# A change to a kernel

A Trainium2 kernel in raw Bass. Each change is traced through the code before it is run; then its result is given, and at the end why.

## The inputs

From the reference program:

~~~python
kernel_name = 'mk_gnn_ffn_d1_gnn_r8_e6b54f'
_drawn_inputs = setup_inputs
def setup_inputs(seed: int=0):
    np.random.seed(seed)
    _w = jnp.asarray
    def _rec_inputs():
        import jax
        import jax.numpy as jnp
        _gk = jax.random.key(seed)
        x = -0.0006008 + 1.001 * jax.random.normal(jax.random.fold_in(_gk, 1), (6250, 256), jnp.float32)
        src = jax.random.randint(jax.random.fold_in(_gk, 2), (100000,), 0, 6250, jnp.int32)
        dst = jax.random.randint(jax.random.fold_in(_gk, 3), (100000,), 0, 6250, jnp.int32)
        _o = jnp.argsort(dst, stable=True)
        src = src[_o]
        dst = dst[_o]
        return (x, src, dst)
    x, src, dst = _rec_inputs()
    def _L0_gnn_setup():
        import jax, jax.numpy as jnp
        import numpy as np
        N_NODES = 1250
        N_EDGES = 40000
        D_IN = 256
        D_OUT = 256
        key = jax.random.key(seed)
        k1, k2, k3, k4 = jax.random.split(key, 4)
        x = jax.random.normal(k1, (N_NODES, D_IN), dtype=jnp.float32)
        edge_index = jax.random.randint(k2, (2, N_EDGES), 0, N_NODES, dtype=jnp.int64)
        weight = jax.random.normal(k3, (2 * D_IN, D_OUT), dtype=jnp.float32) / np.sqrt(2 * D_IN)
        bias = jax.random.normal(k4, (D_OUT,), dtype=jnp.float32)
        return {'x': x, 'edge_index': edge_index, 'weight': weight, 'bias': bias}
    _L0_gnn_all = _L0_gnn_setup()
    _L0_gnn_in = {k: v for k, v in _L0_gnn_all.items() if k in ('weight', 'bias')}
    del _L0_gnn_all
    def _L0_ffn_setup():
        import math
        import jax, jax.numpy as jnp
        import numpy as np
        CAPACITY_FACTOR = 1.25
        key = jax.random.key(seed)
        ks = jax.random.split(key, 5)
        B, L, D, F, E = (8, 1024, 256, 1024, 8)
        h = jax.random.normal(ks[0], (B, L, D), dtype=jnp.float32)
        gate_w = jax.random.normal(ks[1], (D, E), dtype=jnp.float32) * 0.02
        gate_b = jnp.zeros((E,), dtype=jnp.float32)
        w1 = jax.random.normal(ks[2], (E, D, F), dtype=jnp.float32) * (1.0 / math.sqrt(D))
        b1 = jnp.zeros((E, F), dtype=jnp.float32)
        w2 = jax.random.normal(ks[3], (E, F, D), dtype=jnp.float32) * (1.0 / math.sqrt(F))
        b2 = jnp.zeros((E, D), dtype=jnp.float32)
        return {'h': h, 'gate_w': gate_w, 'gate_b': gate_b, 'w1': w1, 'b1': b1, 'w2': w2, 'b2': b2}
    _L0_ffn_all = _L0_ffn_setup()
    _L0_ffn_in = {k: v for k, v in _L0_ffn_all.items() if k in ('gate_w', 'gate_b', 'w1', 'b1', 'w2', 'b2')}
    del _L0_ffn_all
    return {'x': x, 'src': src, 'dst': dst, 'L0_gnn_weight': _L0_gnn_in['weight'], 'L0_gnn_bias': _L0_gnn_in['bias'], 'L0_ffn_gate_w': _L0_ffn_in['gate_w'], 'L0_ffn_gate_b': _L0_ffn_in['gate_b'], 'L0_ffn_w1': _L0_ffn_in['w1'], 'L0_ffn_b1': _L0_ffn_in['b1'], 'L0_ffn_w2': _L0_ffn_in['w2'], 'L0_ffn_b2': _L0_ffn_in['b2']}
def setup_inputs(seed=0):
    import zlib
    import numpy as np
    out = dict(_drawn_inputs(seed))
    spreads = {'L0_ffn_gate_b': (0.0, 0.1), 'L0_ffn_b1': (0.0, 0.8), 'L0_ffn_b2': (0.0, 0.8)}
    factors = {}
    for name, (base, spread) in spreads.items():
        noise = np.random.default_rng([zlib.crc32(name.encode()), seed]).standard_normal(out[name].shape)
        drawn = base * np.exp(spread * noise) if base else spread * noise
        out[name] = jnp.asarray(drawn.astype(out[name].dtype))
    for name, factor in factors.items():
        out[name] = (out[name] * factor).astype(out[name].dtype)
    return out
~~~

## The kernel

This version passes the check below. Parts that the changes do not touch are left out, as marked.

~~~python
import numpy as np
import concourse.bass as bass
from concourse import mybir
from contextlib import ExitStack
FP32 = mybir.dt.float32
BF16 = mybir.dt.bfloat16
I32 = mybir.dt.int32
I16 = mybir.dt.int16
ALU = mybir.AluOpType
ACT = mybir.ActivationFunctionType
AX = mybir.AxisListType.X
P = 128
N = 6250
D = 256
E_EDGES = 100000
NB = -(-N // P)
LAST = N - (NB - 1) * P
TQ = 4
QE = TQ * P
QH = 98
NQ = 2 * QH
QS = 4
# ... lines 23 to 30 left out
EX = 8
F = 1024
JF = F // P
KD = D // P
CAP = -(-5 * N // (4 * EX))
CH = -(-CAP // P)
SLOTS = CH * P
ROW = 260
C_OFF, C_RSTD, C_GATE, C_NODE = D, D + 1, D + 2, D + 3
EPS = 1e-5
AW = D + 1
TRIPS = NQ // QS
C0 = EX
TABW = 2 * TRIPS + 6
NSLOTS = 2 * TRIPS + EX * CH + 6
RV = EX + 1
DISP_ROWS = EX * SLOTS + P
FAR = 1 << 20
def gnn_moe_layer(nc, x, src, dst, gnn_w, gnn_b, gate_w, gate_b, w1, b1, w2, b2, out):
    ds = bass.ds
    xn_d = nc.dram_tensor("xn_d", (N, D), FP32, kind="Internal").ap()
    disp_d = nc.dram_tensor("disp_d", (DISP_ROWS, ROW), FP32, kind="Internal").ap()
    ctx = ExitStack()
    with ctx:
        def sb(name, shape, dt):
            return ctx.enter_context(nc.sbuf_tensor(name, shape, dt))
# ... lines 57 to 63 left out
        ring = sb("ring", [P, 2 * TQ, AW], FP32)
# ... lines 65 to 67 left out
        sel = sb("sel", [P, 2, TQ, P], FP32)
        ident = sb("ident", [P, P], FP32)
        tri = sb("tri", [P, P], BF16)
        ones = sb("ones", [P, P], BF16)
# ... lines 72 to 83 left out
        b1_t = sb("b1_t", [P, EX * JF], FP32)
        qtab = sb("qtab", [1, NQ + QS, 2], I16)
        ntab = sb("ntab", [1, TABW], I16)
        valid = sb("valid", [P, TABW], FP32)
        ctab = sb("ctab", [1, NSLOTS, 2], I16)
        ends = sb("ends", [1, 2], I16)
        last_f = sb("last_f", [1, 1], FP32)
        seen = sb("seen", [P, EX], FP32)
        taken = sb("taken", [1, EX], FP32)
        xb = sb("xb", [P, D], FP32)
        cat = sb("cat", [P, 2 * D], FP32)
        cat_t = sb("cat_t", [P, 2 * KD, P], FP32)
        row = sb("row", [P, ROW], FP32)
        slot = sb("slot", [P, 1], I32)
        left_i = sb("left_i", [1, EX], I32)
        sm = sb("sm", [P, 32], FP32)
        g8 = sb("g8", [P, 8, EX], FP32)
        hot = sb("hot", [P, EX], BF16)
        bn = sb("bn", [P, 6], FP32)
        xs = sb("xs", [P, ROW], FP32)
        ys = sb("ys", [P, ROW], FP32)
        b2_b = sb("b2_b", [P, D], FP32)
        hid = sb("hid", [P, F], FP32)
# ... lines 107 to 112 stand in the diff
            return flat[:, at:at + n]
        XW = XG * D
        xin = [carve(w1_flat, g * XW, XW) for g in range(NG)]
        at = NG * XW
        bn1 = carve(w1_flat, at, XG * 6)
# ... lines 118 to 133 left out
        ps_a = pb("ps_a", [P, 4, P])
        ps_b = pb("ps_b", [P, 512])
        ps_h = pb("ps_h", [P, F])
        ps_t = pb("ps_t", [P, JF, P])
# ... lines 138 to 144 left out
        sp_turn = sem("sp_turn")
# ... lines 146 to 154 left out
        fill_out = sem("fill_out")
# ... lines 156 to 164 left out
        idx_ready = sem("idx_ready")
        gathered = [sem(f"gathered{s}") for s in range(2 * TQ)]
        ring_free = sem("ring_free")
# ... lines 168 to 176 left out
        cat_ps = sem("cat_ps")
        catt_ready = sem("catt_ready")
        z_ready = sem("z_ready")
        norm_ready = sem("norm_ready")
        x1_ready = sem("x1_ready")
        var2_ready = sem("var2_ready")
        stat2_ready = sem("stat2_ready")
        deg_ready = sem("deg_ready")
        ln2_ready = sem("ln2_ready")
        xl_ready = sem("xl_ready")
        xl_ps = sem("xl_ps")
        xlt_ready = sem("xlt_ready")
        logit_ps = sem("logit_ps")
        logit_ready = sem("logit_ready")
        exp_ready = sem("exp_ready")
# ... lines 192 to 195 left out
        disp_out = sem("disp_out")
        code_ready = sem("code_ready")
        ends_ready = sem("ends_ready")
        xs_in = sem("xs_in")
        ys_in = sem("ys_in")
        xc_ready = sem("xc_ready")
        xc_ps = sem("xc_ps")
        xct_ready = sem("xct_ready")
        hid_ps = sem("hid_ps")
        hid_ready = sem("hid_ready")
        hidt_ps = sem("hidt_ps")
        hidt_ready = sem("hidt_ready")
# ... lines 208 to 212 left out
        def chunks(t):
            return t - (C0 - 1)
        @block.sync
        def _(sp):
# ... lines 217 to 244 left out
            def fill_block(i):
                sp.dma_start(disp_d[0:EX * SLOTS, :].rearrange("(e i p) c -> i p e c", p=P, i=CH)[ds(i, 1), :, :, :]
                             .rearrange("i p e c -> p (i e) c"),
                             hid[:, 0:ROW].rearrange("p (a c) -> p a c", a=1).to_broadcast((P, EX, ROW))
                             ).then_inc(fill_out, 16)
            sp.wait_ge(filler, 1)
            sp.dma_start(disp_d[EX * SLOTS:DISP_ROWS, :], hid[:, 0:ROW]).then_inc(x1_out, 16)
# ... lines 252 to 258 left out
            sp.sem_inc(sp_turn, 1)
# ... lines 260 to 270 left out
            blk, blk2 = sp.alloc_register("node_block"), sp.alloc_register("next_node_block")
            code = [sp.alloc_register(n) for n in ("chunk_row", "chunk_expert")]
            last, end, t_reg = (sp.alloc_register(n) for n in ("last_node_slot", "chunk_end", "slot"))
            def next_block(t, known):
                if known is None:
                    sp.load([blk2], ntab[0:1, ds(t, 1)])
                    return sp.snap(sp.snap(blk2, min_val=0, max_val=NB - 2) * P)
# ... lines 278 to 284 stand in the diff
                sp.sem_inc(sp_turn, 1)
                sp.load(code, ctab[0:1, ds(t, 1), :])
                sp.dma_start(xs[:, :], disp_d[ds(sp.snap(code[0], min_val=0, max_val=EX * SLOTS), P), :]
                             ).then_inc(xs_in, 16)
            def load_ys(t):
                sp.load(code, ctab[0:1, ds(t, 1), :])
                first = sp.snap(code[0], min_val=0, max_val=EX * SLOTS)
                e = sp.snap(code[1], min_val=0, max_val=EX - 1)
                if not isinstance(t, int):
                    sp.wait_ge(res_out, 16 * chunks(t))
                sp.dma_start(ys[:, :], disp_d[ds(first, P), :]).then_inc(ys_in, 16)
                sp.dma_start(b2_b[:, :], b2[ds(e, 1), :].to_broadcast((P, D))).then_inc(ys_in, 16)
# ... lines 297 to 303 stand in the diff
                    if known is None:
                        sp.load([blk], ntab[0:1, ds(t, 1)])
                    b = sp.snap(sp.snap(blk, min_val=0, max_val=NB - 2) * P) if known is None else known * P
                    sp.wait_ge(x1_ready, t + 1)
                    sp.dma_start(out[ds(b, rows), :], row[0:rows, 0:D]).then_inc(x1_out, 16)
                    if next_node:
                        load_node(t + 1, next_known, next_rows)
                if chunk:
                    sp.wait_ge(code_ready, chunks(t))
                    sp.wait_ge(xc_ready, chunks(t))
                    if prev:
                        sp.sem_inc(sp_turn, 1)
                        sp.wait_ge(disp_out, 16 * t)
                        sp.wait_ge(x1_out, 16 * t)
                    load_xs(t + 1)
                    load_ys(t)
            sp.wait_ge(qtab_ready, 2)
            sp.wait_ge(x1_out, 16)
            sp.sem_inc(sp_turn, 1)
# ... lines 323 to 330 stand in the diff
            sp.reg_mov(t_reg, TRIPS)
            with sp.While(lambda: sp.snap(t_reg) + 1 < sp.snap(last)):
                trip(sp.snap(t_reg, min_val=TRIPS, max_val=TABW - 4))
                sp.reg_add(t_reg, t_reg, 1)
            trip(sp.snap(t_reg, min_val=TRIPS, max_val=TABW - 4), next_known=NB - 1, next_rows=LAST)
            sp.reg_add(t_reg, t_reg, 1)
            trip(sp.snap(t_reg, min_val=TRIPS, max_val=TABW - 3), known=NB - 1, rows=LAST, next_node=False)
# ... lines 338 to 340 left out
            sp.wait_ge(disp_out, 16 * sp.snap(t_reg))
            sp.wait_ge(x1_out, 16 * sp.snap(t_reg))
            sp.wait_ge(ends_ready, 1)
            sp.sem_inc(sp_turn, 1)
# ... lines 345 to 348 left out
            sp.wait_ge(ys_in, 32 * (sp.snap(t_reg) - C0 + 1))
            sp.wait_ge(xs_in, 16 * (sp.snap(t_reg) - C0 + 1))
            sp.sem_inc(sp_turn, 1)
        @block.gpsimd
        def _(pool):
# ... lines 354 to 365 left out
            pool.memset(ring[:, :, D:AW], 1.0).then_inc(pool_step, 1)
# ... lines 367 to 381 left out
            pool.memset(hid[:, C_NODE:C_NODE + 1], float(FAR)).then_inc(filler, 1)
# ... lines 383 to 395 left out
            for view, dram in ((gb_sb[:, :], gnn_b.rearrange("(a n) -> a n", a=1).to_broadcast((P, D))),
                               (gateb_sb[:, :], gate_b.rearrange("(a n) -> a n", a=1).to_broadcast((P, EX))),
                               (gw_sb[:, :, :], gnn_w.rearrange("(k p) n -> p k n", p=P)),
                               (gatew_sb[:, :, :], gate_w.rearrange("(k p) n -> p k n", p=P))):
                pool.dma_start(view, dram).then_inc(const_in, 16)
# ... lines 401 to 411 stand in the diff
                    bass.IndirectOffsetOnAxis(ap=idx[:, k * TQ + j:k * TQ + j + 1], axis=0)
                ).then_inc(gathered[(k % 2) * TQ + j], 16)
            def dispatch(t, rows=P, fill=False):
                pool.wait_ge(x1_out, 16)
                if fill:
                    pool.sem_inc(pool_turn, 1)
                    pool.wait_ge(fill_out, 16 * (t + 1))
                    pool.sem_inc(pool_turn, 1)
# ... lines 420 to 426 stand in the diff
                pool.sem_inc(pool_turn, 1)
# ... lines 428 to 458 stand in the diff
        @block.scalar
        def _(act):
            def rsqrt_start(to, of, tmp, plus=0.0):
                act.activation(tmp, of, ACT.Ln, bias=plus)
                act.drain()
                return act.activation(to, tmp, ACT.Exp, scale=-0.5)
# ... lines 465 to 472 left out
            for m, to in enumerate((dst_t, src_t)):
                for h, ps in enumerate((ps_a, ps_t)):
                    act.wait_ge(edges_t, 2 * m + h + 1)
                    act.activation(to[:, h * QH:(h + 1) * QH, :].rearrange("p q j -> p j q"),
                                   ps[:, 0:TQ, 0:QH], ACT.Copy).then_inc(edges_copied, 1)
            act.wait_ge(edges_t, 5)
            act.activation(b1_t[:, :], ps_a[:, 0, 0:EX * JF], ACT.Copy).then_inc(edges_copied, 1)
            for g in range(NG):
                act.wait_ge(rstd_ready, g // 2 + 1)
                for b in range(XA):
                    c = g * XG + b
                    last = act.activation(xin[g][:, b * D:(b + 1) * D], xin[g][:, b * D:(b + 1) * D], ACT.Identity,
                                          scale=rstd1[:, c:c + 1], bias=off1[:, c:c + 1])
# ... lines 486 to 489 left out
            blk = act.alloc_register("node_block")
            code = [act.alloc_register(n) for n in ("chunk_row", "chunk_expert")]
            last, end, t_reg = (act.alloc_register(n) for n in ("last_node_slot", "chunk_end", "slot"))
            def prepare_node(t, known=None):
                act.wait_ge(xb_in, 16 * (t + 1))
                act.wait_ge(deg_ready, t + 1)
                act.activation(cat[:, 0:D], xb[:, :], ACT.Identity, scale=rstd1[:, ds(known, 1)],
# ... lines 497 to 503 stand in the diff
                    known = act.snap(blk, min_val=0, max_val=NB - 2)
                if prev:
                    act.wait_ge(xl_ps, t + 1)
# ... lines 507 to 553 stand in the diff
            with act.Fori(C0, TRIPS) as t:
                trip(t)
# ... lines 556 to 571 stand in the diff
            pe.sem_inc(ring_free, 2 * TQ)
            pe.sem_inc(xl_ps, 1)
            pe.sem_inc(y_ready, 1)
            pe.sem_inc(visit_done, 2)
            pe.wait_ge(consts, 1)
# ... lines 577 to 587 left out
            pe.transpose(ps_a[:, 0, 0:EX * JF], b1_r, ident[0:EX * JF, 0:EX * JF]).then_inc(edges_t, 1)
# ... lines 589 to 599 left out
            regs = [pe.alloc_register(f"quad_blocks{i}") for i in range(2 * QS)]
            next_regs = [pe.alloc_register(f"next_quad_blocks{i}") for i in range(2 * QS)]
            code = [pe.alloc_register(m) for m in ("chunk_row", "chunk_expert")]
            last, end, t_reg = (pe.alloc_register(m) for m in ("last_node_slot", "chunk_end", "slot"))
            pe.wait_ge(qtab_ready, 2)
            def visit(t, k, s, final, between=()):
# ... lines 606 to 619 stand in the diff
            def quad(t, k, between):
                pe.reg_mov(b, regs[2 * k])
                with pe.While(lambda: pe.snap(b) < pe.snap(regs[2 * k + 1])):
                    pe.wait_ge(sel_ready, pe.snap(n) + 1)
                    pe.wait_ge(acc_done, pe.snap(n) + 2)
                    visit(t, k, (k + 1) % 2, False)
                    pe.reg_add(n, n, 1)
                    pe.reg_add(b, b, 1)
                pe.wait_ge(sel_ready, pe.snap(n) + 1)
                pe.wait_ge(acc_done, pe.snap(n) + 1)
                visit(t, k, k % 2, True, between)
                pe.reg_add(n, n, 1)
            def trip(t, quads=True, node=True, prev=True, chunk=True, rows=P):
                c = chunks(t)
                expert = []
                def load_expert():
# ... lines 636 to 642 left out
                def cat_transposes():
# ... lines 644 to 646 left out
                    last_.then_inc(cat_ps, 1)
                def xc_transposes():
                    pe.wait_ge(xc_ready, c)
                    for k in range(KD):
                        last_ = pe.transpose(ps_t[:, k, :], hid[:, k * P:(k + 1) * P], ident[:, :])
                    last_.then_inc(xc_ps, 1)
                def linear(h):
                    if h == 0:
                        pe.wait_ge(catt_ready, t + 1)
# ... lines 656 to 658 left out
                    if h == 1:
                        last_.then_inc(z_ready, 1)
                def up(h):
                    if h == 0:
                        pe.wait_ge(xct_ready, c)
# ... lines 664 to 667 left out
                    last_.then_inc(hid_ps, 1)
                def hid_transposes(h):
                    pe.wait_ge(hid_ready, 2 * c - 1 + h)
                    for j in range(h * 4, h * 4 + 4):
                        last_ = pe.transpose(ps_t[:, j, :], hid[:, j * P:(j + 1) * P], ident[:, :])
                    last_.then_inc(hidt_ps, 1)
                def down(js):
                    for j in js:
# ... lines 676 to 679 left out
                        if j % 4 == 0:
                            pe.wait_ge(hidt_ready, 2 * c - 1 + j // 4)
# ... lines 682 to 685 left out
                def xl_transposes():
                    pe.wait_ge(xl_ready, t + 1)
                    for k in range(KD):
                        last_ = pe.transpose(ps_a[:, k, :], cat[:, D + k * P:D + (k + 1) * P], ident[:, :])
                    last_.then_inc(xl_ps, 1)
                def gate():
                    pe.wait_ge(xlt_ready, t + 1)
# ... lines 693 to 696 left out
                def counts():
# ... lines 698 to 703 left out
                def steps(*parts_):
                    def run():
                        for on, f, *args in parts_:
                            if on:
                                f(*args)
                    return run
                plan = [[steps((prev, gate), (chunk, load_expert)),
# ... lines 711 to 713 left out
                        [steps((node, linear, 0)),
                         steps((node, linear, 1)),
                         steps((chunk, up, 0)),
                         steps()],
                        [steps((prev, counts), (chunk, up, 1), (quads, load_quads)),
                         steps((chunk, hid_transposes, 0)),
                         steps((chunk, hid_transposes, 1)),
                         steps((chunk, down, (0, 1)))],
                        [steps((chunk, down, (2, 3))),
# ... lines 723 to 734 stand in the diff
            pe.wait_ge(weights_in, 16 * EX * (KD + JF // 4))
            with pe.Fori(C0, TRIPS) as t:
                trip(t)
            pe.load([last], ends[0:1, 0:1])
            pe.reg_mov(t_reg, TRIPS)
            with pe.While(lambda: pe.snap(t_reg) < pe.snap(last) + 1):
                trip(pe.snap(t_reg, min_val=0, max_val=TABW - 2), quads=False)
# ... lines 742 to 750 left out
        def _(dve):
# ... lines 752 to 755 left out
            dve.sem_inc(acc_done, 1)
            def edge_lists():
# ... lines 758 to 761 left out
                rows = dst_f[0:QH, :].rearrange("p (h e) -> p h e", h=2)
# ... lines 763 to 777 left out
            def slot_tables():
# ... lines 779 to 784 left out
                step = 1
# ... lines 786 to 798 left out
                step = 1
# ... lines 800 to 835 left out
            def rstds(first, groups):
# ... lines 837 to 847 left out
                dve.scalar_tensor_tensor(out=off1[:, lo:hi], in0=mean, scalar=-1.0, in1=rstd1[:, lo:hi],
                                         op0=ALU.mult, op1=ALU.mult).then_inc(rstd_ready, 1)
# ... lines 850 to 873 left out
            def quad_rows(q, k):
                dve.tensor_copy(idx[:, k * TQ:(k + 1) * TQ], src_t[:, ds(q, 1), :]).then_inc(idx_ready, 1)
            def select(q, s, b):
                dve.scalar_tensor_tensor(
# ... lines 878 to 881 left out
                    op0=ALU.add, op1=ALU.is_equal).then_inc(sel_ready, 1)
            def add(s, b):
                to = acc[:, ds(b * AW, AW)]
                dve.tensor_tensor(to, to, ps_q[s][:, 0:AW], ALU.add).then_inc(acc_done, 1)
# ... lines 886 to 896 left out
            blk = dve.alloc_register("node_block")
# ... lines 898 to 926 left out
            def prepare_node(t, known=None):
                c = block_of(t, known)
                dve.tensor_copy(sm[:, 26:27], node_id[:, ds(c, 1)])
                dve.tensor_scalar(sm[:, 21:22], acc[:, ds(c * AW + D, 1)], 1.0, None, ALU.max)
                dve.drain()
                dve.reciprocal(sm[:, 21:22], sm[:, 21:22]).then_inc(deg_ready, 1)
            def chains(*steps):
                steps = [list(c) for c in steps if c]
                for r in range(max([len(c) for c in steps], default=0)):
                    if r:
                        dve.drain()
                    for c in steps:
                        if r < len(c):
                            c[r]()
            def nothing():
                pass
            def finish_row(t):
                def s0():
# ... lines 945 to 948 left out
                def s1():
                    dve.tensor_tensor(g8[:, 6, :], g8[:, 6, :], hot[:, :], ALU.mult)
                    dve.tensor_tensor(seen[:, :], ps_b[:, D + EX:D + 2 * EX], seen[:, :], ALU.add)
                def s2():
                    dve.tensor_reduce(sm[:, 22:23], g8[:, 6, :], AX, ALU.max)
                def s3():
                    dve.tensor_scalar(sm[:, 23:24], sm[:, 22:23], float(CAP), float(EX * SLOTS), ALU.is_gt, ALU.mult)
                    dve.tensor_tensor(sm[:, 24:25], sm[:, 22:23], sm[:, 24:25], ALU.add)
                def s4():
                    dve.tensor_tensor(slot[:, :], sm[:, 23:24], sm[:, 24:25], ALU.add).then_inc(row_ready, 1)
                return [s0, s1, s2, s3, s4]
            def new_row(t):
                dve.wait_ge(norm_ready, t + 1)
                half_newton(sm[:, 0:1], sm[:, 2:3], sm[:, 3:4])
                dve.drain()
# ... lines 964 to 970 stand in the diff
                dve.drain().then_inc(xb_free, 1)
                dve.tensor_tensor(row[:, 0:D], row[:, 0:D], gb_sb[:, :], ALU.add).then_inc(x1_ready, 1)
                dve.drain()
                dve.bn_stats(bn[:, :], row[:, 0:D])
# ... lines 975 to 977 left out
                dve.tensor_scalar(sm[:, 10:11], sm[:, 9:10], EPS, None, ALU.add).then_inc(var2_ready, 1)
            def normalise_row(t):
                dve.wait_ge(ln2_ready, t + 1)
                half_newton(sm[:, 10:11], sm[:, 12:13], sm[:, 13:14])
                dve.tensor_scalar(sm[:, 14:15], sm[:, 8:9], sm[:, 12:13], -1.0, ALU.mult, ALU.mult)
                dve.drain()
# ... lines 984 to 989 stand in the diff
                    dve.tensor_tensor(g8[:, 0, :], ps_b[:, D + 2 * EX:D + 3 * EX], gateb_sb[:, :], ALU.add)
                def s1():
                    dve.tensor_reduce(sm[:, 16:17], g8[:, 0, :], AX, ALU.max, negate=True).then_inc(logit_ready, 1)
                def s2():
                    dve.wait_ge(exp_ready, t + 1)
                    dve.reciprocal(sm[:, 18:19], sm[:, 17:18])
# ... lines 996 to 1004 stand in the diff
                def s7():
                    dve.tensor_scalar(sm[:, 19:20], sm[:, 25:26], valid[:, ds(t, 1)], None, ALU.mult)
                def s8():
# ... lines 1008 to 1018 stand in the diff
                def s2():
                    dve.tensor_reduce(sm[0:1, 27:28], cand, AX, ALU.max)
                def s3():
                    dve.tensor_scalar(hit, rev[0:1, :], sm[0:1, 27:28], None, ALU.is_equal)
                    dve.tensor_scalar(sm[0:1, 28:29], sm[0:1, 27:28], 1.0, -1.0, ALU.max, ALU.mult)
                def s4():
                    dve.tensor_tensor(take, hit, taken[:, :], ALU.mult)
                    dve.tensor_scalar(ctab[0:1, ds(t + 1, 1), 1], sm[0:1, 28:29], float(EX), None, ALU.add)
                def s5():
                    dve.tensor_reduce(sm[0:1, 29:30], take, AX, ALU.max)
                    dve.scalar_tensor_tensor(out=taken[:, :], in0=hit, scalar=float(P), in1=taken[:, :],
                                             op0=ALU.mult, op1=ALU.add)
                def s6():
                    dve.scalar_tensor_tensor(out=sm[0:1, 30:31], in0=sm[0:1, 27:28], scalar=float(-SLOTS),
                                             in1=sm[0:1, 29:30], op0=ALU.mult, op1=ALU.add)
                def s7():
# ... lines 1035 to 1041 stand in the diff
                def s0():
                    if node:
                        dve.wait_ge(cat_ps, t + 1)
                    dve.wait_ge(y_ready, c)
                    dve.wait_ge(ys_in, 32 * c)
                    dve.tensor_tensor(y[:, :], ps_b[:, 0:D], b2_b[:, :], ALU.add).then_inc(y_read, 1)
                def s1():
                    dve.tensor_scalar(y[:, :], y[:, :], ys[:, C_GATE:C_GATE + 1], None, ALU.mult)
                def s2():
                    dve.tensor_scalar(lim, y[:, :], -1e4, 1e4, ALU.max, ALU.min)
                    dve.tensor_tensor(keep, y[:, :], y[:, :], ALU.is_equal)
                def s3():
                    dve.tensor_tensor(lim, lim, keep, ALU.mult)
                def s4():
                    dve.tensor_scalar(keep.bitcast(I32), y[:, :], 0.0, 0.0, ALU.mult, ALU.is_equal)
                def s5():
                    dve.copy_predicated(lim, keep.bitcast(I32), y[:, :])
                    dve.tensor_copy(node_i[:, :], ys[:, C_NODE:C_NODE + 1])
                def s6():
                    dve.tensor_tensor(ys[:, 0:D], lim, ys[:, 0:D], ALU.add)
                def s7():
                    dve.sem_inc(res_ready, 1)
                return [s0, s1, s2, s3, s4, s5, s6, s7]
            def trip(t, quads=True, node=True, prev=True, chunk=True, next_node=True, next_known=None):
                if quads:
                    dve.load(next_regs, qtab[0:1, ds(t * QS + QS, QS), :])
# ... lines 1068 to 1074 stand in the diff
                chains(result(t, node) if chunk else [],
                       ([nothing] if chunk else []) + finish_row(t) if prev else [])
                if quads:
                    add_last(t, 2)
                    select_quad(t, 3)
                    for now, then in zip(regs, next_regs):
                        dve.reg_mov(now, then)
                if node:
                    new_row(t)
                if quads:
                    add_last(t, 3)
                if node:
                    normalise_row(t)
                if quads:
                    select_quad(t + 1, 0)
                if node and next_node:
                    prepare_node(t + 1, next_known)
# ... lines 1092 to 1153 left out
~~~

## The check

Each version is built for the chip and then run in the instruction-level simulator with its race detector on. The run must end, and the outputs must be finite and agree with the reference within bounds. A version can fail by a data race, a semaphore race, a deadlock, NaN or inf, wrong values, a read of memory that it has not written, or a refusal by the build. The simulator fills memory that was never written with NaN and refuses most reads of bytes that still belong to an earlier tile. The race detector takes semaphore waits and drains, with what follows from them, as order. Queue order serves between TensorE's matmuls and transposes, except in the row-tile case below; on another engine it does not order a compute instruction's write after an earlier compute instruction's read, whatever the distance. It also counts as data races, when nothing orders them, two engines on one PSUM bank and 32-partition quadrant, reads included; two matmuls from different row tiles of one tiling mode into one bank and quadrant; and two Pool instructions in which different Q7 cores both read or both write the same 16 partitions, the cores being counted from each operand's start partition. A wait on an engine's compute instruction covers its earlier compute instructions. Most reads of SBUF or PSUM bytes last written under another tensor's name are refused, padding included.

## Change 1, to the kernel above

~~~diff
--- before.py
+++ after.py
@@ -107,6 +107,7 @@
         hid_t = sb("hid_t", [P, JF, P], FP32)
         xc_t = hid_t[:, 0:KD, :]
         node_i = sb("node_i", [P, 1], I32)
+        sent = sb("sent", [P, ROW], FP32)
         w1_flat = w1_sb[:, :, :].rearrange("p k f -> p (k f)")
         w2_flat = w2_sb[:, :, :].rearrange("p j f -> p (j f)")
         def carve(flat, at, n):
@@ -278,7 +279,7 @@
                 return known * P
             def load_node(t, known=None, rows=P):
                 b = next_block(t, known)
-                if not isinstance(t, int):
+                if not (isinstance(t, int) and t == 0):
                     sp.wait_ge(xb_free, t)
                 sp.dma_start(xb[0:rows, :], x[ds(b, rows), :]).then_inc(xb_in, 16)
             def load_xs(t):
@@ -297,7 +298,6 @@
             def trip(t, node=True, chunk=True, known=None, rows=P, next_known=None, next_rows=P, next_node=True,
                      weights=False, prev=True):
                 if weights:
-                    fill_block(t)
                     load_weights(t, 0)
                     load_weights(t, 1)
                 if node:
@@ -323,8 +323,13 @@
             load_node(0)
             load_xs(C0)
             load_ys(C0 - 1)
-            with sp.Fori(0, C0) as t:
+            fill_block(0)
+            with sp.Fori(0, C0 - 1) as t:
                 trip(t, chunk=False, weights=True)
+                sp.wait_ge(disp_out, 16 * (t + 1))
+                sp.sem_inc(sp_turn, 1)
+                fill_block(t + 1)
+            trip(C0 - 1, chunk=False, weights=True)
             with sp.Fori(C0, TRIPS) as t:
                 trip(t)
             sp.load([last], ends[0:1, 0:1])
@@ -401,11 +406,9 @@
             pool.wait_ge(xn_out, 16 * (NG + 2))
             last, end, t_reg = (pool.alloc_register(n) for n in ("last_node_slot", "chunk_end", "slot"))
             def gather(t, k, j):
-                turn = pool.snap(t * QS + (k + 1))
                 if j == 0:
-                    pool.wait_ge(idx_ready, turn)
-                free = pool.snap((t * QS + k) * TQ + j + 1)
-                pool.wait_ge(ring_free, free)
+                    pool.wait_ge(idx_ready, t * QS + (k + 1))
+                pool.wait_ge(ring_free, (t * QS + k) * TQ + j + 1)
                 pool.sem_inc(pool_turn, 1)
                 pool.indirect_dma_start(
                     ring[:, (k % 2) * TQ + j, 0:D], None, xn_d[:, :],
@@ -420,7 +423,7 @@
                 pool.wait_ge(row_ready, t + 1)
                 pool.sem_inc(pool_turn, 1)
                 pool.indirect_dma_start(
-                    disp_d[:, :], bass.IndirectOffsetOnAxis(ap=slot[0:rows, 0:1], axis=0), row[0:rows, :], None,
+                    disp_d[:, :], bass.IndirectOffsetOnAxis(ap=slot[0:rows, 0:1], axis=0), sent[0:rows, :], None,
                     bounds_check=EX * SLOTS - 1, oob_is_err=False).then_inc(disp_out, 16)
             def results(t):
                 pool.wait_ge(res_ready, chunks(t))
@@ -428,31 +431,40 @@
                 pool.indirect_dma_start(
                     out[:, :], bass.IndirectOffsetOnAxis(ap=node_i[:, 0:1], axis=0), ys[:, 0:D], None,
                     bounds_check=N - 1, oob_is_err=False).then_inc(res_out, 16)
-            def trip(t, quads=True, prev=True, chunk=True, rows=P):
-                for k in range(QS):
-                    for j in range(TQ):
-                        if quads:
-                            gather(t, k, j)
+            def quad(t, k):
+                for j in range(TQ):
+                    gather(t, k, j)
+            def scatters(t, prev=True, chunk=True, rows=P, fill=False):
                 if prev:
-                    dispatch(t, rows, fill=not chunk)
+                    dispatch(t, rows, fill)
                 if chunk:
                     results(t)
+            quad(0, 0)
             with pool.Fori(0, C0) as t:
-                trip(t, chunk=False)
-            with pool.Fori(C0, TRIPS) as t:
-                trip(t)
+                for k in range(1, QS):
+                    quad(t, k)
+                quad(t + 1, 0)
+                scatters(t, chunk=False, fill=True)
+            with pool.Fori(C0, TRIPS - 1) as t:
+                for k in range(1, QS):
+                    quad(t, k)
+                quad(t + 1, 0)
+                scatters(t)
+            for k in range(1, QS):
+                quad(TRIPS - 1, k)
+            scatters(TRIPS - 1)
             pool.load([last], ends[0:1, 0:1])
             pool.reg_mov(t_reg, TRIPS)
             with pool.While(lambda: pool.snap(t_reg) < pool.snap(last) + 1):
-                trip(pool.snap(t_reg), quads=False)
+                scatters(pool.snap(t_reg))
                 pool.reg_add(t_reg, t_reg, 1)
-            trip(pool.snap(t_reg), quads=False, rows=LAST)
+            scatters(pool.snap(t_reg), rows=LAST)
             pool.reg_add(t_reg, t_reg, 1)
             pool.wait_ge(ends_ready, 1)
             pool.sem_inc(pool_turn, 1)
             pool.load([end], ends[0:1, 1:2])
             with pool.While(lambda: pool.snap(t_reg) < pool.snap(end)):
-                trip(pool.snap(t_reg), quads=False, prev=False)
+                scatters(pool.snap(t_reg), prev=False)
                 pool.reg_add(t_reg, t_reg, 1)
             results(pool.snap(t_reg))
             pool.wait_ge(res_out, 16 * (pool.snap(t_reg) - C0 + 1))
@@ -497,7 +509,7 @@
                                bias=off1[:, ds(known, 1)])
                 act.activation(cat[:, D:2 * D], acc[:, ds(known * AW, D)], ACT.Identity, scale=sm[:, 21:22]
                                ).then_inc(cat_ready, 1)
-            def trip(t, node=True, prev=True, chunk=True, known=None):
+            def late_trip(t, node=True, prev=True, known=None):
                 c = chunks(t)
                 if node and known is None:
                     act.load([blk], ntab[0:1, ds(t, 1)])
@@ -507,47 +519,72 @@
                     act.activation(cat_t[:, 0:KD, :], ps_a[:, 0:KD, :], ACT.Copy).then_inc(xlt_ready, 1)
                 if node:
                     prepare_node(t, known)
-                if chunk:
-                    act.wait_ge(xs_in, 16 * c)
-                    act.activation(hid[:, 0:D], xs[:, 0:D], ACT.Identity, scale=xs[:, C_RSTD:C_RSTD + 1],
-                                   bias=xs[:, C_OFF:C_OFF + 1]).then_inc(xc_ready, 1)
-                    act.load(code, ctab[0:1, ds(t, 1), :])
-                    e = act.snap(code[1], min_val=0, max_val=EX - 1)
+                if prev:
+                    exponent(t)
                 if node:
                     act.wait_ge(cat_ps, t + 1)
                     act.activation(cat_t[:, :, :], ps_a[:, :, :], ACT.Copy).then_inc(catt_ready, 1)
+                chunk_rows(c)
+                act.load(code, ctab[0:1, ds(t, 1), :])
+                e = act.snap(code[1], min_val=0, max_val=EX - 1)
+                act.wait_ge(xc_ps, c)
+                act.activation(xc_t, ps_t[:, 0:KD, :], ACT.Copy).then_inc(xct_ready, 1)
+                if node:
+                    row_norm(t)
+                hidden(c, e)
+                if node:
+                    next_row(t)
+            def chunk_rows(c):
+                act.wait_ge(xs_in, 16 * c)
+                act.activation(hid[:, 0:D], xs[:, 0:D], ACT.Identity, scale=xs[:, C_RSTD:C_RSTD + 1],
+                               bias=xs[:, C_OFF:C_OFF + 1]).then_inc(xc_ready, 1)
+            def exponent(t):
+                act.wait_ge(logit_ready, t + 1)
+                act.activation(g8[:, 1, :], g8[:, 0, :], ACT.Exp, bias=sm[:, 16:17],
+                               accum_out=sm[:, 17:18]).then_inc(exp_ready, 1)
+            def row_norm(t):
+                act.wait_ge(z_ready, t + 1)
+                act.activation(hid_t[:, KD:2 * KD, :], ps_a[:, 0:KD, :], ACT.Square,
+                               accum_out=sm[:, 0:1])
+                act.drain()
+                rsqrt_start(sm[:, 2:3], sm[:, 0:1], sm[:, 1:2]).then_inc(norm_ready, 1)
+            def hidden(c, e):
+                for h in range(2):
+                    act.wait_ge(hid_ps, 2 * c - 1 + h)
+                    act.activation(hid[:, h * 512:(h + 1) * 512], ps_h[:, h * 512:(h + 1) * 512],
+                                   ACT.Copy).then_inc(hid_ready, 1)
+                for h in range(2):
+                    act.wait_ge(hidt_ps, 2 * c - 1 + h)
+                    for j in range(h * 4, h * 4 + 4):
+                        done = act.activation(hid_t[:, j, :], ps_t[:, j, :], ACT.Relu,
+                                              bias=b1_t[:, ds(e * JF + j, 1)])
+                    done.then_inc(hidt_ready, 1)
+            def next_row(t):
+                act.wait_ge(var2_ready, t + 1)
+                rsqrt_start(sm[:, 12:13], sm[:, 10:11], sm[:, 11:12]).then_inc(ln2_ready, 1)
+                act.wait_ge(stat2_ready, t + 1)
+                act.activation(cat[:, D:2 * D], row[:, 0:D], ACT.Identity, scale=row[:, C_RSTD:C_RSTD + 1],
+                               bias=row[:, C_OFF:C_OFF + 1]).then_inc(xl_ready, 1)
+            def trip(t, chunk=True):
+                c = chunks(t)
+                act.load([blk], ntab[0:1, ds(t, 1)])
+                act.wait_ge(xl_ps, t + 1)
+                act.activation(cat_t[:, 0:KD, :], ps_a[:, 0:KD, :], ACT.Copy).then_inc(xlt_ready, 1)
+                prepare_node(t, act.snap(blk, min_val=0, max_val=NB - 2))
+                if chunk:
+                    chunk_rows(c)
+                    act.load(code, ctab[0:1, ds(t, 1), :])
+                    e = act.snap(code[1], min_val=0, max_val=EX - 1)
+                act.wait_ge(cat_ps, t + 1)
+                act.activation(cat_t[:, :, :], ps_a[:, :, :], ACT.Copy).then_inc(catt_ready, 1)
                 if chunk:
                     act.wait_ge(xc_ps, c)
                     act.activation(xc_t, ps_t[:, 0:KD, :], ACT.Copy).then_inc(xct_ready, 1)
-                if prev:
-                    act.wait_ge(logit_ready, t + 1)
-                    act.activation(g8[:, 1, :], g8[:, 0, :], ACT.Exp, bias=sm[:, 16:17],
-                                   accum_out=sm[:, 17:18]).then_inc(exp_ready, 1)
-                if node:
-                    act.wait_ge(z_ready, t + 1)
-                    act.activation(hid_t[:, KD:2 * KD, :], ps_a[:, 0:KD, :], ACT.Square,
-                                   accum_out=sm[:, 0:1])
-                    act.drain()
-                    rsqrt_start(sm[:, 2:3], sm[:, 0:1], sm[:, 1:2]).then_inc(norm_ready, 1)
+                exponent(t)
+                row_norm(t)
                 if chunk:
-                    for h in range(2):
-                        act.wait_ge(hid_ps, 2 * c - 1 + h)
-                        act.activation(hid[:, h * 512:(h + 1) * 512], ps_h[:, h * 512:(h + 1) * 512],
-                                       ACT.Copy).then_inc(hid_ready, 1)
-                if chunk:
-                    for h in range(2):
-                        act.wait_ge(hidt_ps, 2 * c - 1 + h)
-                        for j in range(h * 4, h * 4 + 4):
-                            done = act.activation(hid_t[:, j, :], ps_t[:, j, :], ACT.Relu,
-                                                  bias=b1_t[:, ds(e * JF + j, 1)])
-                        done.then_inc(hidt_ready, 1)
-                if node:
-                    act.wait_ge(var2_ready, t + 1)
-                    rsqrt_start(sm[:, 12:13], sm[:, 10:11], sm[:, 11:12]).then_inc(ln2_ready, 1)
-                if node:
-                    act.wait_ge(stat2_ready, t + 1)
-                    act.activation(cat[:, D:2 * D], row[:, 0:D], ACT.Identity, scale=row[:, C_RSTD:C_RSTD + 1],
-                                   bias=row[:, C_OFF:C_OFF + 1]).then_inc(xl_ready, 1)
+                    hidden(c, e)
+                next_row(t)
             with act.Fori(0, C0) as t:
                 trip(t, chunk=False)
             act.wait_ge(fill_out, 16 * C0)
@@ -556,16 +593,16 @@
             act.load([last], ends[0:1, 0:1])
             act.reg_mov(t_reg, TRIPS)
             with act.While(lambda: act.snap(t_reg) < act.snap(last)):
-                trip(act.snap(t_reg, min_val=0, max_val=TABW - 3))
+                late_trip(act.snap(t_reg, min_val=0, max_val=TABW - 3))
                 act.reg_add(t_reg, t_reg, 1)
-            trip(act.snap(t_reg, min_val=0, max_val=TABW - 2), known=NB - 1)
+            late_trip(act.snap(t_reg, min_val=0, max_val=TABW - 2), known=NB - 1)
             act.reg_add(t_reg, t_reg, 1)
-            trip(act.snap(t_reg, min_val=0, max_val=TABW - 1), node=False)
+            late_trip(act.snap(t_reg, min_val=0, max_val=TABW - 1), node=False)
             act.reg_add(t_reg, t_reg, 1)
             act.wait_ge(ends_ready, 1)
             act.load([end], ends[0:1, 1:2])
             with act.While(lambda: act.snap(t_reg) < act.snap(end)):
-                trip(act.snap(t_reg, min_val=0, max_val=NSLOTS - 1), node=False, prev=False)
+                late_trip(act.snap(t_reg, min_val=0, max_val=NSLOTS - 1), node=False, prev=False)
                 act.reg_add(t_reg, t_reg, 1)
         @block.tensor
         def _(pe):
@@ -606,14 +643,14 @@
                 ps = ps_q[s]
                 for j in range(TQ):
                     pe.wait_ge(gathered[(k % 2) * TQ + j], 16 * (2 * t + k // 2 + 1))
-                    width = AW if j < TQ - 1 else D
-                    mm = pe.matmul(ps[:, 0:width], sel[:, s, j, :], ring[:, (k % 2) * TQ + j, 0:width],
+                    mm = pe.matmul(ps[:, 0:AW], sel[:, s, j, :], ring[:, (k % 2) * TQ + j, 0:AW],
                                    start=(j == 0), stop=(j == TQ - 1), skip_group_check=True)
                     if final:
                         mm.then_inc(ring_free, 1)
                     if j == TQ - 1:
-                        mm = pe.matmul(ps[:, D:AW], sel[:, s, j, :], ring[:, (k % 2) * TQ + j, D:AW],
-                                       start=False, stop=True, skip_group_check=True)
+                        if final:
+                            mm = pe.matmul(ps[:, AW + 1:AW + 2], ones[:, :], ones[:, 0:1], start=True, stop=True,
+                                           skip_group_check=True)
                         mm.then_inc(visit_done, 1)
                     if j < len(between):
                         between[j]()
@@ -723,12 +760,14 @@
                          steps((chunk, down, (4, 5))),
                          steps((chunk, down, (6, 7))),
                          steps((node, xl_transposes), (quads, turn_quads))]]
-                for k in range(QS):
-                    if quads:
+                if quads:
+                    for k in range(QS):
                         quad(t, k, plan[k])
-                    else:
-                        for step in plan[k]:
-                            step()
+                else:
+                    steps((prev, gate), (node, cat_transposes), (chunk, load_expert), (node, linear, 0),
+                          (node, linear, 1), (prev, counts), (chunk, xc_transposes), (chunk, up, 0), (chunk, up, 1),
+                          (chunk, hid_transposes, 0), (chunk, hid_transposes, 1), (chunk, down, (0, 1, 2, 3)),
+                          (node, xl_transposes), (chunk, down, (4, 5, 6, 7)))()
             pe.load(regs, qtab[0:1, 0:QS, :])
             with pe.Fori(0, C0) as t:
                 trip(t, chunk=False)
@@ -964,7 +1003,6 @@
                 dve.tensor_tensor(sm[:, 4:5], sm[:, 3:4], sm[:, 2:3], ALU.mult)
                 dve.drain()
                 dve.wait_ge(x1_out, 16 * (t + 1))
-                dve.wait_ge(disp_out, 16 * (t + 1))
                 dve.scalar_tensor_tensor(out=row[:, 0:D], in0=ps_a[:, 0:KD, :].rearrange("p k d -> p (k d)"), scalar=sm[:, 4:5], in1=xb[:, :],
                                          op0=ALU.mult, op1=ALU.add)
                 dve.tensor_copy(row[:, C_NODE:C_NODE + 1], sm[:, 26:27])
@@ -984,6 +1022,12 @@
                 dve.tensor_tensor(row[:, C_RSTD:C_RSTD + 1], sm[:, 13:14], sm[:, 12:13], ALU.mult)
                 dve.tensor_tensor(row[:, C_OFF:C_OFF + 1], sm[:, 13:14], sm[:, 14:15], ALU.mult)
                 dve.drain().then_inc(stat2_ready, 1)
+            def send_copy(t):
+                def copy():
+                    if not isinstance(t, int):
+                        dve.wait_ge(disp_out, 16 * t)
+                    dve.tensor_copy(sent[:, :], row[:, :])
+                return [nothing, copy]
             def route(t):
                 def s0():
                     dve.wait_ge(logit_ps, t + 1)
@@ -996,9 +1040,9 @@
                 def s3():
                     dve.tensor_scalar(g8[:, 2, :], g8[:, 1, :], sm[:, 18:19], None, ALU.mult)
                 def s4():
-                    dve.tensor_reduce(row[:, C_GATE:C_GATE + 1], g8[:, 2, :], AX, ALU.max)
+                    dve.tensor_reduce(sent[:, C_GATE:C_GATE + 1], g8[:, 2, :], AX, ALU.max)
                 def s5():
-                    dve.scalar_tensor_tensor(out=g8[:, 3, :], in0=g8[:, 2, :], scalar=row[:, C_GATE:C_GATE + 1],
+                    dve.scalar_tensor_tensor(out=g8[:, 3, :], in0=g8[:, 2, :], scalar=sent[:, C_GATE:C_GATE + 1],
                                              in1=rev9[:, :], op0=ALU.is_equal, op1=ALU.mult)
                 def s6():
                     dve.tensor_reduce(sm[:, 25:26], g8[:, 3, :], AX, ALU.max)
@@ -1008,11 +1052,15 @@
                     dve.tensor_scalar(hot[:, :], rev9[:, :], sm[:, 19:20], None, ALU.is_equal).then_inc(hot_ready, 1)
                 return [s0, s1, s2, s3, s4, s5, s6, s7, s8]
             def choose(t, whole=True):
-                lim, least = (float((CAP // P) * P), float(P)) if whole else (float(CAP), 1.0)
-                have, cand, hit, take = (g8[0:1, r, :] for r in (4, 5, 4, 7))
+                least = float(P) if whole else 1.0
+                have, cand, hit, take, full = (g8[0:1, r, :] for r in (4, 5, 4, 7, 7))
                 def s0():
-                    dve.scalar_tensor_tensor(out=have, in0=seen[0:1, :], scalar=lim, in1=taken[:, :],
+                    dve.scalar_tensor_tensor(out=have, in0=seen[0:1, :], scalar=float(CAP), in1=taken[:, :],
                                              op0=ALU.min, op1=ALU.subtract)
+                    if whole:
+                        dve.tensor_scalar(full, seen[0:1, :], float(CAP), float(P - 1), ALU.is_ge, ALU.mult)
+                def top_up():
+                    dve.tensor_tensor(have, have, full, ALU.add)
                 def s1():
                     dve.scalar_tensor_tensor(out=cand, in0=have, scalar=least, in1=rev[0:1, :],
                                              op0=ALU.is_ge, op1=ALU.mult)
@@ -1035,7 +1083,7 @@
                     dve.tensor_scalar(ctab[0:1, ds(t + 1, 1), 0], sm[0:1, 30:31], float(EX * SLOTS), None, ALU.add)
                 def s8():
                     dve.sem_inc(code_ready, 1)
-                return [s0, s1, s2, s3, s4, s5, s6, s7, s8]
+                return [s0] + ([top_up] if whole else []) + [s1, s2, s3, s4, s5, s6, s7, s8]
             def result(t, node):
                 c = chunks(t)
                 y, keep, lim = b2_b, cat[:, 0:D], cat[:, D:2 * D]
@@ -1068,7 +1116,8 @@
                     dve.wait_ge(cat_ready, t + 1)
                     add_last(t, 0)
                     select_quad(t, 1)
-                chains(route(t) if prev else [], choose(t, whole=prev) if chunk else [])
+                chains(route(t) if prev else [], choose(t, whole=prev) if chunk else [],
+                       send_copy(t) if prev else [])
                 if quads:
                     add_last(t, 1)
                     select_quad(t, 2)
~~~

### Trace

**1. Hunks in order.**
- `sent`: new SBUF tile [128,260] fp32, 1040 bytes per partition.
- SP `load_node`: only t = 0 skips the `xb_free` wait.
- SP fills: `fill_block` leaves `trip`. Fill 0 goes first, later ones follow a `disp_out` wait, and trip 7 is peeled with a Python int.
- Pool: snaps dropped in `gather`, `dispatch` reads `sent`, and quad (t+1,0) is issued before `scatters(t)`.
- ACT: split into `trip` and `late_trip`, with another order in the latter.
- PE: the last matmul is AW wide, with a tiny one at column AW+1 on final visits. Late trips get another step order.
- DVE: `new_row` loses `disp_out`, `send_copy` is added, the gate goes to `sent`, and `choose` gains `full` and `top_up`.

**2. Space.** The printed tiles sum to about 33.7 KB. The weights, `acc` and other tiles have unseen declarations, so the total cannot be formed. Growth is 1040 bytes. A refusal for space stays a small open risk.

**3. Is `sent` ordered between DVE and Pool?** In trip t the chain runs `nothing` at r=0 and the copy at r=1 after a drain, behind `dve.wait_ge(disp_out, 16 * t)`. Dispatches 0..t-1 have then landed. Route s4 writes `sent[:, C_GATE]` at r=4, after drains, and s5 reads it after another. Pool waits `row_ready >= t+1`, which finish_row s4 raises later on DVE. At t=0 the wait is for 0; at t=8 it is for 128, which is eight dispatches. `slot` is rewritten in finish_row(t), also behind that wait. A Python-int t would skip the wait. The DVE trip calls are left out; the Fori and While forms printed on the other engines give non-int values there.

**4. Who wrote what the copy reads?** `row[:, :]` includes C_GATE, which no printed line writes any more. At t=0 the other columns are unwritten by `new_row` as well. The old dispatch(0) named all of `row` as its source before any `new_row`, which points to an initial fill in the left-out Pool lines. The printed lines cannot settle it. From t=1 on, columns 0..257 and 259 come from new_row and normalise_row, ending in `dve.drain().then_inc(stat2_ready, 1)`. The copied gate column is replaced by s4 before dispatch.

**5. `row` without the old wait.** new_row(t) overwrites `row` after `x1_out >= 16*(t+1)`: the filler plus outs 0..t-1. The DVE copy is followed by chain drains. ACT's read of `row` precedes `norm_ready` t+1 on ACT. Pool no longer reads `row`, so every reader is covered.

**6. What else did the removed wait order?** It put dispatch(t) before `x1_ready` t+1, and so before SP's `load_xs(t+1)` and `load_ys(t)`. SP now waits only for `disp_out >= 16*t`, so dispatch(t) can be in flight during those reads of `disp_d`. choose(t) runs before finish_row(t) updates `seen`, so its chunk lies below the rows of dispatch(t). Dispatch(t) writes ranks above `seen`. With seen=300, taken=128, the chunk is rows 128..255 and the new writes start at 300. The dummy chunk starts at EX*SLOTS, outside `bounds_check`. The bytes are disjoint. The prior kernel already left results(t), an indirect write of `out`, unordered with the direct block write in SP trip t, as `res_out` is waited only afterwards in load_ys. That passed, so disjoint runtime rows are evidently accepted.

Can `disp_out >= 16*t` be met by mixed increments? Dispatch(t) follows `row_ready` t+1, which follows DVE's wait for 16*t, so no.

**7. top_up.** CAP = 977, SLOTS = 1024. For seen >= 977 and taken = 896: have = 81, plus 127 = 208 >= 128, so the chunk 896..1023 is taken. At taken = 1024: -47+127 = 80, not taken. Rows 977..1023 are never dispatched, because ranks above CAP get an out-of-bounds slot, so they hold filler FAR. The expert gets no later rows. `full` and `take` share g8 row 7: read at r=1, rewritten at r=5, with drains between. The left-out `ends` computation now sees CAP-taken = -47; a shift of 80 by 7 would give 0, but that line is unseen.

**8. Fills.** fill_block(t+1) follows `disp_out >= 16*(t+1)`. Pool's dispatch(t+1) waits `fill_out >= 16*(t+2)`. Iterations 0..6 issue fills 1..7, eight in all, matching ACT's `16 * C0`. Fill reads of `hid` precede ACT's chunk writes by that same wait. SP trip 7 is an int; its load_node(8) now waits `xb_free` 8, as required. Waits on `sp_turn` are unseen.

**9. Deadlock over Pool order.** Dispatch(t) now follows quad (t+1,0), which needs `ring_free` 16(t+1)+4. With 8 initially and 4 per quad, that means quad (t,2) is finished. PE and DVE in trip t need only `disp_out` 16*t. Dispatch(t-1) follows quad (t,0), which needs (t-1,2). For idx (t+1,0), DVE may have to enter trip t+1, where `cat_ready` needs load_node(t+1). SP issues that before its disp_out wait in trip t. No cycle at t=0, 8 or 48. Pool's last loop body is t=47 with quad (48,0), then quads (48,1..3): all 196 quads. Each ring slot's counts match `gathered`.

**10. PE visit.** Non-final visits put `visit_done` on the last data matmul. Final visits put `ring_free` there and `visit_done` on the tiny one, so counts are unchanged. `start=True` clears bits of a finished group; data stay, and the next group also starts with a clear. Column 258 is read by nobody. TensorE completes matmuls in order, as the Trainium skill's TensorE page states, so DVE's read follows all of them. bf16 `ones` into fp32 PSUM is legal. `ps_q`'s width is unseen; it needs at least 259 of the bank's 512 columns.

**11. Late orders.** PE: gate, cat transposes, load_expert, linear 0/1, counts, xc transposes, up, hid transposes, down 0-3, xl transposes, down 4-7. ACT: xlt, node, exponent, catt, chunk rows, xct, norm, hidden, next row. Counts needs `hot_ready`, hence `exp_ready`, and the exponent now precedes the cat_ps wait. xc_ready follows catt, whose input precedes linear. Hidden needs both transposes, and xl needs next_row after them. All progress. Does ACT overwrite `hid_t` while the previous down(4..7) reads it? Both z_ready(t) and xc_ps(t) come after it in PE order, so the writes are behind it. Counts and down touching `ps_b` against DVE reads rest on left-out waits. Result s0's `cat_ps` is met before counts, so an unseen y_read wait there would not hang. Main ACT trips keep the old instruction order.

**12. Weighing.** No printed line leads to a failure. The riskiest access is the full `row` copy at t=0, whose closing memset is unseen. Next is the unordered but byte-disjoint `disp_d` read against dispatch(t), closed by `sp.wait_ge(disp_out, 16 * t)` with choose's use of the older `seen`. Space and `ps_q` width remain small risks. The forecast is a pass.

Verdict before the run: it passes the check (chance of passing: 73 in 100).

### Result

The version passed the check. It also gave the right result on a Trainium2 chip.

## Why change 1 passed

A near version failed with a semaphore race:

~~~text
SemaphoreRace: SP (I-142) increments semaphore 123:fill_out from 16 to 32 and is not ordered after Pool (I-864)'s wait for it >= 16, which can be met by SP (I-142) (incremented it to 16) and also by this update: on hardware the wait may pass after either.
~~~

From that version to this one:

~~~diff
--- before.py
+++ after.py
@@ -280,5 +280,5 @@
             def load_node(t, known=None, rows=P):
                 b = next_block(t, known)
-                if not isinstance(t, int):
+                if not (isinstance(t, int) and t == 0):
                     sp.wait_ge(xb_free, t)
                 sp.dma_start(xb[0:rows, :], x[ds(b, rows), :]).then_inc(xb_in, 16)
@@ -299,5 +299,4 @@
                      weights=False, prev=True):
                 if weights:
-                    fill_block(t)
                     load_weights(t, 0)
                     load_weights(t, 1)
@@ -325,6 +324,11 @@
             load_xs(C0)
             load_ys(C0 - 1)
-            with sp.Fori(0, C0) as t:
+            fill_block(0)
+            with sp.Fori(0, C0 - 1) as t:
                 trip(t, chunk=False, weights=True)
+                sp.wait_ge(disp_out, 16 * (t + 1))
+                sp.sem_inc(sp_turn, 1)
+                fill_block(t + 1)
+            trip(C0 - 1, chunk=False, weights=True)
             with sp.Fori(C0, TRIPS) as t:
                 trip(t)
~~~

The easiest place to break was `fill_out`. SP raises it by 16 per fill, and Pool's `dispatch(t)` waits `fill_out >= 16 * (t + 1)`. The rule comes from the message: the update from 16 to 32 must be ordered after the wait for 16, or else after the update to 16 that the wait counts.

Before change 1, `new_row(t)` waited `disp_out >= 16 * (t + 1)` before `x1_ready`, on which SP waits in trip t. Pool's fill wait precedes that dispatch, so it also preceded `fill_block(t + 1)`. Change 1 removes this wait, leaving SP only with orders that do not include dispatch(t).

The near version lacked the wait but still called `fill_block(t)` inside `trip`. Nothing ordered fill 1 after fill 0's completion either, so fill 1 could raise `fill_out` to 32 while Pool's wait for 16 was open, exactly as reported.

This version puts `sp.wait_ge(disp_out, 16 * (t + 1))` before `fill_block(t + 1)`. At t=0, `disp_out` reaches 16 only after Pool passed its wait for 16 and its scatter landed. At t=6 the wait is for 112, before fill 7 raises `fill_out` from 112 to 128. Fill 0 has no predecessor, and trip 7 is peeled because no fill follows it. The peeled call passes a Python int, so the changed `load_node` condition keeps its `xb_free` wait. Without that condition, the peeled form is not run.

The trace in hindsight. The forecast was right. Step 8 was the nearest: it counted eight fills and both waits, but never asked whether SP's next increment follows Pool's earlier wait or the increments which that wait counts; it follows neither in the near version, which is its fault. Step 6 saw what else the removed `disp_out` wait had ordered, yet looked only at `disp_d` reads and the increments of `disp_out`, not at `fill_out`. Steps 2, 4, 10 and 11 left space, the first copy's gate column, the width of `ps_q` and the `ps_b` waits to unseen lines. Step 6 inferred from the earlier pass that disjoint runtime rows are accepted. The simulator pass settles these doubts for the checker, and the right chip result agrees.

To carry over. When a completion wait is removed from one engine, follow the chain it carried to other engines, and check that each repeated increment still comes after the wait on the previous value, or after the increments which that wait counts.
